# Spare TensorE products around the start-up weight products, with the first input split and the output-bias split moved later

A Trainium2 kernel in raw Bass, reviewed for correctness before it was run.

## The reference

~~~python
import numpy as np
import jax
import jax.numpy as jnp
def _softmax(x, axis=-1):
    return jax.nn.softmax(x, axis=axis)
def _gelu(x):
    return jax.nn.gelu(x, approximate=True)
def _silu(x):
    return jax.nn.silu(x)
def _sigmoid(x):
    return jax.nn.sigmoid(x)
def _layernorm(x, axis=-1, eps=1e-05):
    m = jnp.mean(x, axis=axis, keepdims=True)
    v = jnp.var(x, axis=axis, keepdims=True)
    return (x - m) / jnp.sqrt(v + eps)
def _scatter_add(tgt, idx, src, axis=0):
    return tgt.at[idx].add(src)
def _segment_sum(src, seg, n):
    return jax.ops.segment_sum(src, seg, n)
kernel_name = 'mk_seq_postln_d2_jaxref_r8_fa47ae'
def setup_inputs(seed: int=0):
    np.random.seed(seed)
    _w = jnp.asarray
    def _L0_attn_setup():
        import jax, jax.numpy as jnp
        import numpy as np
        B, L, H, I, K, G = (2, 512, 128, 256, 4, 8)
        EPS = 1e-05
        def _layernorm(x, g, b):
            m = x.mean(-1, keepdims=True)
            v = jnp.var(x, axis=-1, keepdims=True)
            return (x - m) * jax.lax.rsqrt(v + EPS) * g + b
        key = jax.random.key(seed)
        ks = jax.random.split(key, 8)
        s = 0.02
        return {'hidden_states': jax.random.normal(ks[0], (B, L, H), jnp.float32), 'in_proj_w': jax.random.normal(ks[1], (2 * I, H), jnp.float32) * s, 'conv_w': jax.random.normal(ks[2], (I, I // G, K), jnp.float32) * s, 'conv_b': jax.random.normal(ks[3], (I,), jnp.float32) * s, 'ln_g': jnp.ones((I,), jnp.float32), 'ln_b': jnp.zeros((I,), jnp.float32), 'fc_w': jax.random.normal(ks[4], (H, I), jnp.float32) * s, 'fc_b': jnp.zeros((H,), jnp.float32), 'cproj_w': jax.random.normal(ks[5], (I, H), jnp.float32) * s, 'cproj_b': jnp.zeros((I,), jnp.float32), 'out_w': jax.random.normal(ks[6], (H, I), jnp.float32) * s}
    _L0_attn_in = _L0_attn_setup()
    def _L0_ffn_setup():
        import jax, jax.numpy as jnp
        import numpy as np
        TOP_K = 2
        def _route(x2d, gate_w, num_experts, top_k):
            scores = jax.nn.softmax((x2d @ gate_w.T).astype(jnp.float32), axis=1)
            top_scores, sel = jax.lax.top_k(scores, top_k)
            sel_flat = sel.reshape(-1)
            counts = jnp.bincount(sel_flat, length=num_experts)
            order = jnp.argsort(sel_flat, stable=True)
            top_scores_sorted = top_scores.reshape(-1)[order]
            token_idx = order // top_k
            return (top_scores_sorted, token_idx, counts)
        def _grouped_swiglu(xr, w1, w2, w3, eid):
            out = jnp.zeros((xr.shape[0], w2.shape[-1]), dtype=xr.dtype)
            for e in range(w1.shape[0]):
                xe = jnp.where((eid == e)[:, None], xr, 0.0)
                h = jax.nn.silu(xe @ w1[e]) * (xe @ w3[e])
                out = out + h @ w2[e]
            return out
        key = jax.random.key(seed)
        ks = jax.random.split(key, 5)
        bs, slen, dim, hidden, E = (2, 256, 128, 352, 8)
        x = jax.random.normal(ks[0], (bs, slen, dim), dtype=jnp.float32)
        gate_w = jax.random.normal(ks[1], (E, dim), dtype=jnp.float32) * 0.02
        w1 = jax.random.normal(ks[2], (E, dim, hidden), dtype=jnp.float32) * 0.02
        w2 = jax.random.normal(ks[3], (E, hidden, dim), dtype=jnp.float32) * 0.02
        w3 = jax.random.normal(ks[4], (E, dim, hidden), dtype=jnp.float32) * 0.02
        return {'x': x, 'gate_w': gate_w, 'w1': w1, 'w2': w2, 'w3': w3}
    _L0_ffn_in = _L0_ffn_setup()
    def _L1_attn_setup():
        import jax, jax.numpy as jnp
        import numpy as np
        B, N, D = (4, 512, 128)
        H, M = (16, 32)
        DH = D // H
        def _feature_map(t, omega):
            t_omega = jnp.einsum('bhnd,dm->bhnm', t, omega)
            norm_sq = 0.5 * jnp.sum(t * t, axis=-1, keepdims=True)
            return jnp.exp(t_omega - norm_sq)
        key = jax.random.key(seed)
        ks = jax.random.split(key, 6)
        x = jax.random.normal(ks[0], (B, N, D), dtype=jnp.float32)
        Wqkv = jax.random.normal(ks[1], (D, 3 * D), dtype=jnp.float32) * 0.02
        bqkv = jnp.zeros((3 * D,), dtype=jnp.float32)
        Wout = jax.random.normal(ks[2], (D, D), dtype=jnp.float32) * 0.02
        bout = jnp.zeros((D,), dtype=jnp.float32)
        omega = jax.random.normal(ks[3], (DH, M), dtype=jnp.float32)
        return {'x': x, 'Wqkv': Wqkv, 'bqkv': bqkv, 'Wout': Wout, 'bout': bout, 'omega': omega}
    _L1_attn_in = _L1_attn_setup()
    def _L1_ffn_setup():
        import jax, jax.numpy as jnp
        import numpy as np
        D_IN, D_HID = (128, 512)
        def _ternary(key, shape):
            return jax.random.randint(key, shape, -1, 2).astype(jnp.float32)
        def _tlin(x, w, s):
            return jnp.einsum('bsi,oi->bso', x, w) * s
        key = jax.random.key(seed)
        ks = jax.random.split(key, 12)
        inv = lambda fan: 1.0 / np.sqrt(fan).astype(np.float32)
        return {'x': jax.random.normal(ks[0], (4, 256, D_IN), dtype=jnp.float32), 'w1_w': _ternary(ks[1], (D_HID, D_IN)), 'w1_s': jax.random.uniform(ks[2], (D_HID,), dtype=jnp.float32) * inv(D_IN), 'w2_w': _ternary(ks[3], (D_HID, D_IN)), 'w2_s': jax.random.uniform(ks[4], (D_HID,), dtype=jnp.float32) * inv(D_IN), 'h1_w': _ternary(ks[5], (D_HID, D_HID)), 'h1_s': jax.random.uniform(ks[6], (D_HID,), dtype=jnp.float32) * inv(D_HID), 'h2_w': _ternary(ks[7], (D_HID, D_HID)), 'h2_s': jax.random.uniform(ks[8], (D_HID,), dtype=jnp.float32) * inv(D_HID), 'w3_w': _ternary(ks[9], (D_IN, D_HID)), 'w3_s': jax.random.uniform(ks[10], (D_IN,), dtype=jnp.float32) * inv(D_HID)}
    _L1_ffn_in = _L1_ffn_setup()
    _d = {'L0_attn_hidden_states': _L0_attn_in['hidden_states'], 'L0_attn_in_proj_w': _L0_attn_in['in_proj_w'], 'L0_attn_conv_w': _L0_attn_in['conv_w'], 'L0_attn_conv_b': _L0_attn_in['conv_b'], 'L0_attn_ln_g': _L0_attn_in['ln_g'], 'L0_attn_ln_b': _L0_attn_in['ln_b'], 'L0_attn_fc_w': _L0_attn_in['fc_w'], 'L0_attn_fc_b': _L0_attn_in['fc_b'], 'L0_attn_cproj_w': _L0_attn_in['cproj_w'], 'L0_attn_cproj_b': _L0_attn_in['cproj_b'], 'L0_attn_out_w': _L0_attn_in['out_w'], 'L0_ffn_gate_w': _L0_ffn_in['gate_w'], 'L0_ffn_w1': _L0_ffn_in['w1'], 'L0_ffn_w2': _L0_ffn_in['w2'], 'L0_ffn_w3': _L0_ffn_in['w3'], 'L1_attn_Wqkv': _L1_attn_in['Wqkv'], 'L1_attn_bqkv': _L1_attn_in['bqkv'], 'L1_attn_Wout': _L1_attn_in['Wout'], 'L1_attn_bout': _L1_attn_in['bout'], 'L1_attn_omega': _L1_attn_in['omega'], 'L1_ffn_w1_w': _L1_ffn_in['w1_w'], 'L1_ffn_w1_s': _L1_ffn_in['w1_s'], 'L1_ffn_w2_w': _L1_ffn_in['w2_w'], 'L1_ffn_w2_s': _L1_ffn_in['w2_s'], 'L1_ffn_h1_w': _L1_ffn_in['h1_w'], 'L1_ffn_h1_s': _L1_ffn_in['h1_s'], 'L1_ffn_h2_w': _L1_ffn_in['h2_w'], 'L1_ffn_h2_s': _L1_ffn_in['h2_s'], 'L1_ffn_w3_w': _L1_ffn_in['w3_w'], 'L1_ffn_w3_s': _L1_ffn_in['w3_s']}
    _x0 = _d['L0_attn_hidden_states']
    _d['L0_attn_hidden_states'] = jax.random.normal(jax.random.fold_in(jax.random.key(seed), 1), (8, 256, 128), dtype=_x0.dtype)
    del _x0
    return _d
def reference(L0_attn_hidden_states, L0_attn_in_proj_w, L0_attn_conv_w, L0_attn_conv_b, L0_attn_ln_g, L0_attn_ln_b, L0_attn_fc_w, L0_attn_fc_b, L0_attn_cproj_w, L0_attn_cproj_b, L0_attn_out_w, L0_ffn_gate_w, L0_ffn_w1, L0_ffn_w2, L0_ffn_w3, L1_attn_Wqkv, L1_attn_bqkv, L1_attn_Wout, L1_attn_bout, L1_attn_omega, L1_ffn_w1_w, L1_ffn_w1_s, L1_ffn_w2_w, L1_ffn_w2_s, L1_ffn_h1_w, L1_ffn_h1_s, L1_ffn_h2_w, L1_ffn_h2_s, L1_ffn_w3_w, L1_ffn_w3_s):
    def _L0_attn_ref(hidden_states, in_proj_w, conv_w, conv_b, ln_g, ln_b, fc_w, fc_b, cproj_w, cproj_b, out_w):
        import jax, jax.numpy as jnp
        import numpy as np
        B, L, H, I, K, G = (2, 512, 128, 256, 4, 8)
        EPS = 1e-05
        def _layernorm(x, g, b):
            m = x.mean(-1, keepdims=True)
            v = jnp.var(x, axis=-1, keepdims=True)
            return (x - m) * jax.lax.rsqrt(v + EPS) * g + b
        p = hidden_states @ in_proj_w.T
        h, gate = (p[..., :I], p[..., I:])
        gate = jax.nn.silu(gate)
        hc = jnp.transpose(h, (0, 2, 1))
        conv = jax.lax.conv_general_dilated(hc, conv_w, window_strides=(1,), padding=[(K - 1, 0)], feature_group_count=G, dimension_numbers=('NCH', 'OIH', 'NCH'))
        conv = conv + conv_b[None, :, None]
        h = jnp.transpose(conv, (0, 2, 1)) * gate
        residual = h
        hn = _layernorm(h, ln_g, ln_b)
        m = jax.nn.silu(hn @ fc_w.T + fc_b) @ cproj_w.T + cproj_b
        h = m + residual
        return h @ out_w.T
    def _L0_ffn_ref(x, gate_w, w1, w2, w3):
        import jax, jax.numpy as jnp
        import numpy as np
        TOP_K = 2
        def _route(x2d, gate_w, num_experts, top_k):
            scores = jax.nn.softmax((x2d @ gate_w.T).astype(jnp.float32), axis=1)
            top_scores, sel = jax.lax.top_k(scores, top_k)
            sel_flat = sel.reshape(-1)
            counts = jnp.bincount(sel_flat, length=num_experts)
            order = jnp.argsort(sel_flat, stable=True)
            top_scores_sorted = top_scores.reshape(-1)[order]
            token_idx = order // top_k
            return (top_scores_sorted, token_idx, counts)
        def _grouped_swiglu(xr, w1, w2, w3, eid):
            out = jnp.zeros((xr.shape[0], w2.shape[-1]), dtype=xr.dtype)
            for e in range(w1.shape[0]):
                xe = jnp.where((eid == e)[:, None], xr, 0.0)
                h = jax.nn.silu(xe @ w1[e]) * (xe @ w3[e])
                out = out + h @ w2[e]
            return out
        bs, slen, dim = x.shape
        E, top_k = (gate_w.shape[0], TOP_K)
        x2d = x.reshape(bs * slen, dim)
        top_scores, token_idx, counts = _route(x2d, gate_w, E, top_k)
        routed_in = (x2d[token_idx].astype(jnp.float32) * top_scores[:, None]).astype(x.dtype)
        Tr = bs * slen * top_k
        eid = jnp.repeat(jnp.arange(E), counts, total_repeat_length=Tr)
        routed_out = _grouped_swiglu(routed_in, w1, w2, w3, eid)
        out = jnp.zeros((bs * slen, dim), dtype=x.dtype).at[token_idx].add(routed_out)
        return out.reshape(bs, slen, dim)
    def _L1_attn_ref(x, Wqkv, bqkv, Wout, bout, omega):
        import jax, jax.numpy as jnp
        import numpy as np
        B, N, D = (4, 512, 128)
        H, M = (16, 32)
        DH = D // H
        def _feature_map(t, omega):
            t_omega = jnp.einsum('bhnd,dm->bhnm', t, omega)
            norm_sq = 0.5 * jnp.sum(t * t, axis=-1, keepdims=True)
            return jnp.exp(t_omega - norm_sq)
        b, n, d = x.shape
        qkv = x @ Wqkv + bqkv
        q, k, v = jnp.split(qkv, 3, axis=-1)
        def to_heads(t):
            return t.reshape(b, n, H, DH).transpose(0, 2, 1, 3)
        q, k, v = (to_heads(q), to_heads(k), to_heads(v))
        q_prime = _feature_map(q, omega)
        k_prime = _feature_map(k, omega)
        k_sum = jnp.sum(k_prime, axis=2)
        denominator = jnp.einsum('bhnm,bhm->bhn', q_prime, k_sum)[..., None]
        k_v = jnp.einsum('bhnm,bhnd->bhmd', k_prime, v)
        numerator = jnp.einsum('bhnm,bhmd->bhnd', q_prime, k_v)
        out = numerator / (denominator + 1e-06)
        out = out.transpose(0, 2, 1, 3).reshape(b, n, d)
        return out @ Wout + bout
    def _L1_ffn_ref(x, w1_w, w1_s, w2_w, w2_s, h1_w, h1_s, h2_w, h2_s, w3_w, w3_s):
        import jax, jax.numpy as jnp
        import numpy as np
        D_IN, D_HID = (128, 512)
        def _ternary(key, shape):
            return jax.random.randint(key, shape, -1, 2).astype(jnp.float32)
        def _tlin(x, w, s):
            return jnp.einsum('bsi,oi->bso', x, w) * s
        h = jax.nn.silu(_tlin(x, w1_w, w1_s)) * _tlin(x, w2_w, w2_s)
        h = jax.nn.gelu(_tlin(h, h1_w, h1_s), approximate=False)
        h = jax.nn.gelu(_tlin(h, h2_w, h2_s), approximate=False)
        return _tlin(h, w3_w, w3_s)
    x = L0_attn_hidden_states
    x = _layernorm(x + _L0_attn_ref(x, L0_attn_in_proj_w, L0_attn_conv_w, L0_attn_conv_b, L0_attn_ln_g, L0_attn_ln_b, L0_attn_fc_w, L0_attn_fc_b, L0_attn_cproj_w, L0_attn_cproj_b, L0_attn_out_w), axis=-1)
    x = _layernorm(x + _L0_ffn_ref(x, L0_ffn_gate_w, L0_ffn_w1, L0_ffn_w2, L0_ffn_w3), axis=-1)
    x = _layernorm(x + _L1_attn_ref(x, L1_attn_Wqkv, L1_attn_bqkv, L1_attn_Wout, L1_attn_bout, L1_attn_omega), axis=-1)
    x = _layernorm(x + _L1_ffn_ref(x, L1_ffn_w1_w, L1_ffn_w1_s, L1_ffn_w2_w, L1_ffn_w2_s, L1_ffn_h1_w, L1_ffn_h1_s, L1_ffn_h2_w, L1_ffn_h2_s, L1_ffn_w3_w, L1_ffn_w3_s), axis=-1)
    return x
_drawn_inputs = setup_inputs
def setup_inputs(seed=0):
    import zlib
    import numpy as np
    out = dict(_drawn_inputs(seed))
    spreads = {'L0_attn_ln_g': (1.0, 0.2),
     'L0_attn_ln_b': (0.0, 0.1),
     'L0_attn_fc_b': (0.0, 0.1),
     'L0_attn_cproj_b': (0.0, 0.1),
     'L1_attn_bqkv': (0.0, 0.1),
     'L1_attn_bout': (0.0, 0.1)}
    factors = {}
    for name, (base, spread) in spreads.items():
        noise = np.random.default_rng([zlib.crc32(name.encode()), seed]).standard_normal(out[name].shape)
        drawn = base * np.exp(spread * noise) if base else spread * noise
        out[name] = jnp.asarray(drawn.astype(out[name].dtype))
    for name, factor in factors.items():
        out[name] = (out[name] * factor).astype(out[name].dtype)
    return out
~~~

## The kernel before

This version passed the check below.

Parts that the change does not touch are left out, as marked.

~~~python
import numpy as np
import concourse.bass as bass
from concourse import mybir
from contextlib import ExitStack
P = 128
BATCHES, SEQ, D = 8, 256, 128
TOKENS = BATCHES * SEQ
TILES = SEQ // P
INNER, TAPS, GROUPS = 256, 4, 8
PAD = TAPS - 1
GROUP_WIDTH = INNER // GROUPS
EXPERTS, TOP_K, HIDDEN = 8, 2, 352
HIDDEN_TILES = -(-HIDDEN // P)
SLOT_TILES = TOKENS * TOP_K // P + EXPERTS - 1
DUMMY_TILES = EXPERTS - 1
FULL_AFTER = ((4, 9), (6, 6))
AHEAD = sum(n for _, n in FULL_AFTER)
PHASE_ENDS = [b for b, _ in FULL_AFTER] + [TOKENS // 256]
PHASE_TILES = [n for _, n in FULL_AFTER] + [SLOT_TILES - AHEAD]
PHASE_FIRST = [sum(PHASE_TILES[:k]) for k in range(len(PHASE_TILES))]
PHASES = len(PHASE_TILES)
STEP_K = TILES * TOP_K
WIDE = D + 2
AT_SCORE, AT_DEST = D, D + 1
ANSWERS = TOKENS * TOP_K + (EXPERTS + DUMMY_TILES) * P
RING = 11
EARLY_BATCHES = 4
FIRST_TILES = TOKENS // BATCHES * EARLY_BATCHES * TOP_K // P + EXPERTS - 1 - FULL_AFTER[0][1]
FIRST_END = AHEAD + FIRST_TILES
REGION = TOKENS + P
ROWS = EXPERTS * REGION + DUMMY_TILES * P
HEADS, FEATS = 16, 32
HEAD_DIM = D // HEADS
GROUP_HEADS = P // FEATS
HEAD_GROUPS = HEADS // GROUP_HEADS
FF = 512
FF_TILES = FF // P
ATTENTION_STEPS, MLP_LAG = 12, 3
EARLY = 2
FLY = 3
EPS = 1e-5
ROUTE_BANK = (6, 6, 6, 6, 6, 6, 6, 7)
AT_RANK = SEQ + 32
AT_COUNT = AT_RANK + TILES * EXPERTS
TABLE_STEPS = 16
SPLIT_AT = (15, 17, 19, 21, 27, 29, 31, 33)
EXPERTS_AT = {0: (0, 1), 1: (2, 3), 2: (4, 5), 3: (6,), 4: (7,)}
LOW_FIRST = {2: 2, 3: 4, 4: 6, 5: 7}
LOW_LAST = {1: (0, 1), 2: (3,), 3: (5,)}
C_IDENT, C_BEFORE, C_KVMASK = 0, P, 2 * P
C_IOTA = C_KVMASK + 2 * FEATS
C_BASE = C_IOTA + EXPERTS
C_UPTO = C_BASE + EXPERTS
C_TILE = C_UPTO + EXPERTS * EXPERTS
C_ROW = C_TILE + SLOT_TILES
MEMSETS = 5
C_TINY = C_ROW + SLOT_TILES
C_DEST = C_TINY + 1
C_SPLIT = C_DEST + BATCHES * TILES * TOP_K
C_ALL = C_SPLIT + 3
def steps(engine, count, lag, step, ahead=0, first=0, left=0):
    for i in range(first, lag + 1):
        step(i)
    with engine.Fori(lag + 1, count - ahead) as i:
        step(i)
    for i in range(count - ahead, count + lag - left):
        step(i)
def attention(step, first=0, end=ATTENTION_STEPS):
    for s in range(first, end):
        step(s)
def alone(engine, carrier):
    engine.sem_inc(carrier, 1)
def live(n, count):
    return not isinstance(n, int) or 0 <= n < count
def wait(engine, semaphore, value):
    if not isinstance(value, int) or value > 0:
        engine.wait_ge(semaphore, value)
def build(nc, A, out):
    fp32, f32r, bf16 = mybir.dt.float32, mybir.dt.float32r, mybir.dt.bfloat16
    u32, i32 = mybir.dt.uint32, mybir.dt.int32
    ALU, ACT, AX = mybir.AluOpType, mybir.ActivationFunctionType, mybir.AxisListType
    ctx = ExitStack()
    with ctx:
        def sb(name, shape, dt=fp32):
            return ctx.enter_context(nc.sbuf_tensor("sb_" + name, shape, dt))
        def sems(prefix, names):
            return {n: ctx.enter_context(nc.semaphore(f"{prefix}_{n}")) for n in names.split()}
        routed = nc.dram_tensor("routed", [ROWS, WIDE], fp32).ap()
        answers = nc.dram_tensor("answers", [ANSWERS, D], fp32).ap()
# ... lines 90 to 97 left out
        xT_in = sb("xT_in", [P, BATCHES, PAD + SEQ])
        conv_bd = sb("conv_bd", [P, 2, TAPS * P])
        ln_gb = sb("ln_gb", [P, 4])
        fc_b = sb("fc_b", [P, 1])
# ... lines 102 to 111 left out
        ff_in = conv_bd[:, :, :]
        conv_own = conv_bd[:, 0, 0:2 * TAPS * GROUP_WIDTH].rearrange("p (t k) -> p t k", t=2)
        ff_s = sb("ff_s", [P, 4, FF_TILES])
        ff_out_s = sb("ff_out_s", [P, D])
# ... lines 116 to 228 left out
        qp = act1_room[:, 0:HEAD_GROUPS * SEQ].rearrange("p (g t) -> p g t", t=SEQ)
        def over(parts, first, n, k):
            return parts[:, :, :].rearrange("p e c -> p (e c)")[:, first:first + n * k].rearrange("p (n k) -> p n k", k=k)
        x3T_hi, x3T_lo = (over(w, 0, BATCHES, SEQ) for w in (w13_hi, w13_lo))
# ... lines 233 to 244 left out
        ps = ctx.enter_context(nc.psum_tensor("ps", [P, 8, 512], fp32))
# ... lines 246 to 267 left out
        mo_out = [ctx.enter_context(nc.semaphore(f"mo_stored{j}")) for j in range(FLY)]
        mo_in = [ctx.enter_context(nc.semaphore(f"mo_loaded{j}")) for j in range(FLY)]
        at_got = [ctx.enter_context(nc.semaphore(f"at_got{b}")) for b in range(BATCHES)]
# ... lines 271 to 274 left out
        block = ctx.enter_context(nc.Block())
        def loaded(engine, table, first, count, most):
            return nc.values_load_multi_w_load_instructions(table[0:1, bass.ds(first, count)], engines=(engine,),
                                                            min_val=0, max_val=most, skip_runtime_bounds_check_because="the table is built within these bounds")[1]
        @block.sync
        def _(sp):
            for tile, src in ((w_h, "w_h"), (conv_own, "conv_own")):
                sp.dma_start(tile[:, :, :], A[src]).then_inc(ld["front"], 16)
            sp.dma_start(xT_in[:, 0, :], A["xT"][:, 0, :]).then_inc(ld["x_first"], 16)
            for tile, src in ((fc_wT, "fc_wT"), (cproj, "cproj"), (out_wT, "out_wT")):
                sp.dma_start(tile[:, :, :], A[src]).then_inc(ld["conv"], 16)
            sp.dma_start(conv_b[:, :], A["conv_b"]).then_inc(ld["bias"], 16)
            sp.dma_start(const[:, :], A["const"]).then_inc(ld["const"], 16)
# ... lines 288 to 294 left out
            for tile, src in ((qk_w, "qk_w"), (omega, "omega")):
                sp.dma_start(tile[:, :, :], A[src]).then_inc(ld["att"], 16)
            for tile, src in ((qk_b, "qk_b"), (wv, "wv"), (bv, "bv"), (wout, "wout"), (bout, "bout")):
                sp.dma_start(tile[:, :], A[src]).then_inc(ld["att"], 16)
            sp.dma_start(ff_s[:, :, :], A["ff_s"]).then_inc(ld["ff"], 16)
            sp.dma_start(ff_out_s[:, :], A["ff_out_s"]).then_inc(ld["ff"], 16)
            sp.wait_ge(wt["conv_mm"], 2)
            sp.dma_start(ff_in[:, :, :], A["ff_in"]).then_inc(ld["ff"], 16)
            def load_rows(first, count):
                start = loaded(mybir.EngineType.SP, start_t, first, count, ROWS - P)
                for k in range(count):
# ... lines 306 to 310 left out
                    sp.dma_start(routed_row(t), routed[bass.ds(start[k], P), :]).then_inc(mo_in[t % FLY], 16)
            def pads(first, count):
                end = loaded(mybir.EngineType.SP, ends, first, count, EXPERTS * REGION)
                for k in range(count):
# ... lines 315 to 365 left out
        def _(pool):
            pool.memset(ones[:, :], 1.0).then_inc(wt["memset"], 1)
            pool.memset(ones_bf[:, :], 1.0).then_inc(wt["memset"], 1)
            pool.memset(ones_all, 1.0).then_inc(wt["memset"], 1)
            pool.memset(minus_half[:, :], -0.5).then_inc(wt["memset"], 1)
            pool.memset(eps[:, :], EPS).then_inc(wt["memset"], 1)
            def inverse_root(sem_mv, sem, n, mv_, veps_, rstd_, tiles):
# ... lines 373 to 378 left out
                last.then_inc(sem, 1)
            pool.wait_ge(wt["memset"], MEMSETS)
            pool.wait_ge(ld["const"], 16)
            nc.gpsimd.tensor_copy(rows_of[:, :, :, AT_DEST].bitcast(u32),
                                  const[:, C_DEST:C_SPLIT].bitcast(u32).rearrange("p (b r) -> p b r", b=BATCHES)).then_inc(wt["memset"], 1)
            pool.wait_ge(wt["memset"], MEMSETS + 1)
            def scatter(b, some):
                phase = sum(b >= end for end in PHASE_ENDS)
# ... lines 387 to 435 left out
            def scaled_out():
                nc.gpsimd.tensor_tensor(ff_out_w[:, :, :], ff_out[:, :, :],
                                        ff_out_s[:, :].unsqueeze(1).to_broadcast([P, FF_TILES, D]), ALU.mult).then_inc(wt["ff_out"], 1)
            def split_bout(n):
                less = [const[:, C_SPLIT + k:C_SPLIT + k + 1] for k in range(3)]
# ... lines 441 to 550 left out
        def _(act):
            act.dma_start(w_gate[:, :], A["w_gate"]).then_inc(ld["front"], 16)
            for tile, src in ((ln_gb, "ln_gb"), (fc_b, "fc_b"), (cproj_b, "cproj_b"), (gate_wT, "gate_wT")):
                act.dma_start(tile[:, :], A[src]).then_inc(ld["conv"], 16)
            act.wait_ge(wt["memset"], MEMSETS)
            nc.scalar.activation(touched[:, :], ones[:, 0:1], ACT.Silu)
            act.wait_ge(ld["front"], 16 * 3)
            nc.scalar.activation(front_hi[:, TAPS, :], w_gate[:, :], ACT.Copy).then_inc(wt["front_hi"], 1)
            def front_high(t):
                act.wait_ge(wt["conv_mm"], t + 1)
                nc.scalar.activation(front_hi[:, 0:TAPS, t * P:(t + 1) * P].rearrange("p k (g o) -> p k g o", o=GROUP_WIDTH),
                                     front_of(t), ACT.Copy).then_inc(wt["front_hi"], 1)
            def high_part(b):
                if b <= 1:
                    act.wait_ge(ld["x"] if b else ld["x_first"], 16)
                wait(act, g0["front"], b - 1)
                nc.scalar.activation(xT_hi[:, b % 2, :], xT_in[:, b, :], ACT.Copy).then_inc(g0["x_hi"], 1)
            def gate_of(b):
                act.wait_ge(g0["front"], b + 1)
                wait(act, g0["h"], b)
                nc.scalar.activation(gate[:, :, :], front_ps[b % 2][:, :, INNER:], ACT.Silu).then_inc(g0["gate"], 1)
            high_part(0)
            for t in range(2):
                front_high(t)
            high_part(1)
            def x1_of(b):
                act.wait_ge(g0["x1_tr"], b + 1)
                wait(act, g0["logits"], b)
                nc.scalar.activation(x1T[:, :], ps[:, ROUTE_BANK[b], 0:SEQ], ACT.Copy).then_inc(g0["x1T"], 1)
                act.wait_ge(g0["x1"], b + 1)
                nc.scalar.activation(rows_by_k[:, b, :, 1, 0:D], rows_by_k[:, b, :, 0, 0:D], ACT.Copy).then_inc(g0["kept"], 1)
            def mid_of(b):
                act.wait_ge(g0["pre_tr"], b + 1)
                act.wait_ge(wt["small"], 2)
                wait(act, g0["out"], b)
                nc.scalar.activation(mid[:, :], ps[:, 5, SEQ:], ACT.Silu, bias=fc_bias[:, 0:1]).then_inc(g0["mid"], 1)
            def exps_of(b):
                if live(b, BATCHES):
                    act.wait_ge(g0["below"], b + 1)
                    wait(act, g0["score"], b)
                    nc.scalar.activation(exps[:, :, :], below[:, :, :], ACT.Exp).then_inc(g0["exps"], 1)
            def hidden_rows(b):
                act.wait_ge(g0["tr"], b + 1)
                wait(act, g0["out"], b - 1)
                nc.scalar.activation(hT[:, b % 2, :, :].rearrange("p t f -> p (t f)"), ps[:, 4, :], ACT.Copy).then_inc(g0["hT"], 1)
            def conv_step(i):
                if live(i + 1, BATCHES) and i > 0:
                    high_part(i + 1)
                if live(i - 1, BATCHES):
                    hidden_rows(i - 1)
# ... lines 601 to 773 left out
        def _(dve):
            V = nc.vector
            def by_tile(rows):
                return rows.rearrange("p (t d) -> p t d", d=D)
            def split(hi, lo, src, sem_hi, sem_lo, n):
                V.tensor_copy(hi, src).then_inc(sem_hi, 1)
                dve.wait_ge(sem_hi, n)
                V.tensor_tensor(lo, src, hi.bitcast(fp32), ALU.subtract).then_inc(sem_lo, 1)
            def row_sums(src, stats_, tiles, width, sem):
                for t in range(tiles):
                    last = V.bn_stats(stats_[:, t, :], src[:, t * width:(t + 1) * width])
                last.then_inc(sem, 1)
            def row_moments(stats_, mv_, tiles, sem, n):
# ... lines 787 to 790 left out
                last.then_inc(sem, 1)
            def moments(src, stats_, mv_, tiles, width, sem, n):
                row_sums(src, stats_, tiles, width, sem)
                row_moments(stats_, mv_, tiles, sem, n)
            def normalise(dst, src, mv_, rstd_, tiles, width, sem):
                for t in range(tiles):
                    cols = slice(t * width, (t + 1) * width)
                    last = V.tensor_scalar(dst[:, cols], src[:, cols], mv_[:, t, 0:1], rstd_[:, t:t + 1],
                                           ALU.subtract, ALU.mult)
                last.then_inc(sem, 1)
            def normalise_rows(b, src, mv_, rstd_, sem):
                for t in range(TILES):
                    last = V.scalar_tensor_tensor(x_kept[:, b, t, :], src[:, t * D:(t + 1) * D], mv_[:, t, 0:1],
                                                  rstd_[:, t:t + 1].to_broadcast([P, D]), ALU.subtract, ALU.mult)
                last.then_inc(sem, 1)
            V.memset(earlier[:, :, :], 0.0).then_inc(wt["before"], 1)
            V.memset(taken[:, :], 0.0).then_inc(wt["before"], 1)
            V.memset(upto[:, :], 0.0).then_inc(wt["before"], 1)
            V.memset(region_step[:, :], float(REGION)).then_inc(wt["before"], 1)
            V.memset(region_2[:, :], float(REGION)).then_inc(wt["before"], 1)
            V.memset(upto_2[:, :], 0.0).then_inc(wt["before"], 1)
            dve.wait_ge(wt["before"], 6)
            V.memset(region_2[:, EXPERTS - 1:EXPERTS], -float((EXPERTS - 1) * REGION)).then_inc(wt["before"], 1)
            def low_part(b):
                dve.wait_ge(g0["x_hi"], b + 1)
                wait(dve, g0["front"], b - 1)
                V.tensor_tensor(xT_lo[:, b % 2, :], xT_in[:, b, :], xT_hi[:, b % 2, :].bitcast(fp32), ALU.subtract).then_inc(g0["x_lo"], 1)
            dve.wait_ge(wt["front_hi"], 1)
            V.tensor_tensor(front_lo[:, TAPS, :], w_gate[:, :], front_hi[:, TAPS, :].bitcast(fp32), ALU.subtract).then_inc(wt["front_lo"], 1)
            low_part(0)
            for t in range(2):
                dve.wait_ge(wt["front_hi"], t + 2)
                V.tensor_tensor(front_lo[:, 0:TAPS, t * P:(t + 1) * P].rearrange("p k (g o) -> p k g o", o=GROUP_WIDTH), front_of(t),
                                front_hi[:, 0:TAPS, t * P:(t + 1) * P].bitcast(fp32).rearrange("p k (g o) -> p k g o", o=GROUP_WIDTH),
                                ALU.subtract).then_inc(wt["front_lo"], 1)
            dve.wait_ge(ld["conv"], 16 * 7)
            for t in range(2):
                V.tensor_copy(cproj_bb[:, t, :], cproj_b[:, t:t + 1].to_broadcast([P, P])).then_inc(wt["cproj_bb"], 1)
                V.tensor_scalar(fc_g[:, t, :], fc_wT[:, t, :], ln_gb[:, t:t + 1], None, ALU.mult).then_inc(wt["fc_g"], 1)
            dve.wait_ge(ld["const"], 16)
            V.tensor_copy(before[:, :], const[:, C_BEFORE:C_BEFORE + P]).then_inc(wt["before"], 1)
            V.tensor_scalar(base_row[:, :, :], const[:, C_BASE:C_BASE + EXPERTS].unsqueeze(1).to_broadcast([P, TILES, EXPERTS]),
                            ident[:, 0:1], None, ALU.mult).then_inc(wt["before"], 1)
            V.tensor_copy(first_rows[:, :], const[:, C_ROW:C_ROW + max(PHASE_TILES)]).then_inc(wt["before"], 1)
            V.tensor_copy(tiny3[:, :], const[:, C_TINY:C_TINY + 1].to_broadcast([P, 2])).then_inc(at["tiny3"], 1)
            dve.wait_ge(ld["bias"], 16)
            less = [const[:, C_SPLIT + n:C_SPLIT + n + 1] for n in range(3)]
            def split3(parts, src, whole, part, rest, sem):
                if src is not whole:
                    V.tensor_copy(whole, src).then_inc(wt["small"], 1)
                V.tensor_copy(parts, src).then_inc(sem, 1)
                if src is not whole:
                    dve.wait_ge(wt["small"], 3)
                dve.wait_ge(sem, 1)
                V.tensor_scalar(part, parts, less[0], None, ALU.mult).then_inc(sem, 1)
                dve.wait_ge(sem, 2)
                V.tensor_tensor(rest, whole, part, ALU.subtract).then_inc(sem, 1)
                dve.wait_ge(sem, 3)
                V.tensor_copy(parts, rest).then_inc(sem, 1)
                dve.wait_ge(sem, 4)
                V.tensor_scalar(part, parts, less[1], None, ALU.mult).then_inc(sem, 1)
                dve.wait_ge(sem, 5)
                V.tensor_tensor(rest, rest, part, ALU.subtract).then_inc(sem, 1)
                dve.wait_ge(sem, 6)
                V.tensor_scalar(parts, rest, less[2], None, ALU.mult).then_inc(sem, 1)
            whole_b = conv_b[:, :]
            split3(conv_b3[:, :], whole_b, whole_b, b_part, b_rest, wt["conv_b3"])
            def small_weights():
                dve.wait_ge(wt["small_mm"], 4)
                V.scalar_tensor_tensor(fc_g[:, :, :], ps[:, 2, 0:D].unsqueeze(1).to_broadcast([P, 2, D]), -1.0 / INNER, fc_g[:, :, :],
                                       ALU.mult, ALU.add).then_inc(wt["fc_g"], 1)
                V.tensor_copy(mid_out[:, :], ps[:, 4, 0:D]).then_inc(wt["small"], 1)
                V.tensor_tensor(fc_bias[:, :], ps[:, 6, 0:1], fc_b[:, :], ALU.add).then_inc(wt["small"], 1)
                split3(out_b3[:, :], ps[:, 5, 0:D], out_bias, b_part[:, 0:D], b_rest[:, 0:D], wt["out_b3"])
            iota = const[:, C_IOTA:C_IOTA + EXPERTS]
            base = const[:, C_BASE:C_BASE + EXPERTS]
            logits = [ps[:, n, SEQ:SEQ + TILES * EXPERTS].rearrange("p (t e) -> p t e", e=EXPERTS) for n in ROUTE_BANK]
            rank_ps = [ps[:, n, AT_RANK:AT_RANK + TILES * EXPERTS].rearrange("p (t e) -> p t e", e=EXPERTS) for n in ROUTE_BANK]
            def best(b):
                dve.wait_ge(g0["logits"], b + 1)
                alone(dve, carrier["dve"])
                for t in range(TILES):
                    last = V.max(top[:, t, :], logits[b][:, t, :])
                last.then_inc(g0["choice"], 1)
            def best_at(b):
                dve.wait_ge(g0["choice"], 4 * b + 1)
                alone(dve, carrier["dve"])
                for t in range(TILES):
                    last = V.max_index(top_at[:, t, :], top[:, t, :], logits[b][:, t, :])
                last.then_inc(g0["choice"], 1)
                wait(dve, g0["exps"], b)
                V.tensor_tensor(below[:, :, :], top[:, :, :], top[:, :, 0:1].to_broadcast([P, TILES, EXPERTS]),
                                ALU.subtract).then_inc(g0["below"], 1)
            by_choice = chosen[:, :, :].rearrange("p (t k) e -> p t k e", k=TOP_K)
            def mark(b):
                dve.wait_ge(g0["choice"], 4 * b + 2)
                V.tensor_tensor(by_choice, iota.unsqueeze(1).unsqueeze(1).to_broadcast([P, TILES, TOP_K, EXPERTS]),
                                top_at[:, :, 0:TOP_K].unsqueeze(3).to_broadcast([P, TILES, TOP_K, EXPERTS]),
                                ALU.is_equal).then_inc(g0["choice"], 1)
            def mark_both(b):
# ... lines 891 to 909 left out
            def share_tiles(phase):
# ... lines 911 to 915 left out
                dve.wait_ge(tb["step"], at + 3)
                V.tensor_tensor(upto_p[:, :, :], tri, avail[:, :].unsqueeze(1).to_broadcast([P, EXPERTS, EXPERTS]), ALU.mult).then_inc(tb["step"], 1)
                dve.wait_ge(tb["step"], at + 4)
                V.reduce_sum(upto[:, 1:], upto_p[:, :, :], axis=AX.X).then_inc(tb["step"], 1)
# ... lines 920 to 923 left out
            def list_tiles(phase):
                at, n = TABLE_STEPS * phase + 7, PHASE_TILES[phase]
                mine = slice(PHASE_FIRST[phase], PHASE_FIRST[phase] + n)
                dve.wait_ge(tb["step"], at)
                V.tensor_tensor(past[:, 0:n, :], upto[:, 1:].unsqueeze(1).to_broadcast([P, n, EXPERTS]),
                                const[:, C_TILE:C_TILE + n].unsqueeze(2).to_broadcast([P, n, EXPERTS]), ALU.is_le).then_inc(tb["step"], 1)
                V.scalar_tensor_tensor(skip_rows[:, :], share[:, :], -float(P), region_step[:, :], ALU.mult, ALU.add).then_inc(tb["step"], 1)
                dve.wait_ge(tb["step"], at + 2)
                V.tensor_tensor(past_rows[:, 0:n, :], past[:, 0:n, :], skip_rows[:, :].unsqueeze(1).to_broadcast([P, n, EXPERTS]),
                                ALU.mult).then_inc(tb["step"], 1)
                V.reduce_sum(expert_f[:, 0:n], past[:, 0:n, :], axis=AX.X).then_inc(tb["step"], 1)
# ... lines 935 to 958 left out
            def first_steps():
                dve.wait_ge(tb["rest"], 5)
                V.tensor_tensor(upto_p[:, :, :], tri, first_share[:, :].unsqueeze(1).to_broadcast([P, EXPERTS, EXPERTS]), ALU.mult).then_inc(tb["rest"], 1)
                V.tensor_tensor(step_2[:, :], taken[:, 1:], taken[:, 0:2 * EXPERTS], ALU.subtract).then_inc(tb["rest"], 1)
                dve.wait_ge(tb["rest"], 6)
# ... lines 964 to 968 left out
            def share_rest():
# ... lines 970 to 975 left out
                dve.wait_ge(tb["step"], at + 3)
                V.tensor_tensor(upto_p[:, :, :], tri, share[:, :].unsqueeze(1).to_broadcast([P, EXPERTS, EXPERTS]), ALU.mult).then_inc(tb["step"], 1)
                V.scalar_tensor_tensor(step_2[:, EXPERTS:], share[:, :], -float(P), step_2[:, EXPERTS:], ALU.mult, ALU.add).then_inc(tb["step"], 1)
                dve.wait_ge(tb["step"], at + 4)
# ... lines 980 to 991 left out
            def rest_past(at, n, regions):
                dve.wait_ge(g0["tr"], BATCHES)
                dve.wait_ge(tb["step"], at)
                V.tensor_tensor(past_2, upto_2[:, 1:].unsqueeze(1).to_broadcast([P, n, regions]),
                                const[:, C_TILE:C_TILE + n].unsqueeze(2).to_broadcast([P, n, regions]), ALU.is_le).then_inc(tb["step"], 1)
                dve.wait_ge(tb["step"], at + 1)
                V.tensor_tensor(past_rows_2, past_2, step_2[:, :].unsqueeze(1).to_broadcast([P, n, regions]), ALU.mult).then_inc(tb["step"], 1)
            def rest_sums(at, n):
                V.reduce_sum(expert_f[:, 0:n], past_2, axis=AX.X).then_inc(tb["step"], 1)
# ... lines 1001 to 1019 left out
            def weigh(b):
# ... lines 1021 to 1025 left out
                V.tensor_tensor(rows_by_k[:, b, :, :, AT_SCORE], exps[:, :, 0:TOP_K],
                                rdenom[:, :].unsqueeze(2).to_broadcast([P, TILES, TOP_K]), ALU.mult).then_inc(g0["score"], 1)
            def weigh_and_place(b):
                dve.wait_ge(g0["exps"], b + 1)
# ... lines 1030 to 1033 left out
                V.tensor_tensor(rank_of[:, :, :].rearrange("p (t k) e -> p t k e", k=TOP_K), by_choice,
                                rank_ps[b].unsqueeze(2).to_broadcast([P, TILES, TOP_K, EXPERTS]),
                                ALU.mult).then_inc(g0["place"], 1)
                dve.wait_ge(g0["weigh"], 2 * b + 1)
                V.reciprocal(rdenom[:, :], denom[:, :]).then_inc(g0["weigh"], 1)
                V.tensor_tensor(earlier[:, 0, :], earlier[:, 1, :], either[:, 1, :], ALU.add).then_inc(g0["carry"], 1)
                dve.wait_ge(g0["place"], b + 1)
                with nc.allow_low_precision(reason="one term of the sum is a whole number, the rest are zero"):
                    V.reduce_sum(row[:, b, :], rank_of[:, :, :], axis=AX.X).then_inc(g0["row"], 1)
                dve.wait_ge(g0["weigh"], 2 * b + 2)
                V.tensor_tensor(rows_by_k[:, b, :, :, AT_SCORE], exps[:, :, 0:TOP_K],
                                rdenom[:, :].unsqueeze(2).to_broadcast([P, TILES, TOP_K]), ALU.mult).then_inc(g0["score"], 1)
            h_flat = h[:, :, :].rearrange("p t f -> p (t f)")
            def gated(b):
# ... lines 1048 to 1087 left out
                row_moments(stats_h, mv_h, TILES, g0["mv"], b + 1)
            def conv_step(i):
                if live(i - 3, BATCHES):
                    choose(i - 3)
                if live(i - 2, BATCHES):
                    residual(i - 2)
                if live(i + 1, BATCHES):
                    low_part(i + 1)
                if i == 0:
                    small_weights()
                if live(i - 1, BATCHES):
                    scaled_product(i - 1)
                if live(i - 3, BATCHES):
                    weigh_and_place(i - 3)
                if live(i - 2, BATCHES):
                    first_norm(i - 2)
                if i - 2 == PHASE_ENDS[0]:
                    share_tiles(0)
                if i in LOW_FIRST:
                    low_part_of_expert(LOW_FIRST[i])
                gate_and_moments(i)
                for e in LOW_LAST.get(i, ()):
                    low_part_of_expert(e)
                if i - 2 == PHASE_ENDS[0]:
                    list_tiles(0)
            for i in range(BATCHES):
                conv_step(i)
            def low_row(t):
                if live(t, SLOT_TILES):
                    dve.wait_ge(mo["hi"], t + 1)
                    wait(dve, mo["up"], t - FLY + 1)
                    V.tensor_tensor(rT_lo[:, t % FLY, :], ps[:, 0, 0:P], rT_hi[:, t % FLY, :].bitcast(fp32),
                                    ALU.subtract).then_inc(mo["lo"], 1)
            def gated_row(u):
                if live(u, SLOT_TILES):
                    dve.wait_ge(mo["act1"], u + 1)
                    if u == 0:
                        dve.wait_ge(wt["hid_zero"], 1)
                    wait(dve, mo["hid_tr"], u - FLY + 1)
                    V.scalar_tensor_tensor(hid[:, u % FLY, 0:HIDDEN], ps[:, 3 + u % 2, 0:HIDDEN], routed_row(u)[:, AT_SCORE:AT_SCORE + 1],
                                           act1[:, u % FLY, :], ALU.mult, ALU.mult).then_inc(mo["hid"], 1)
            def turned_row(u):
                if live(u, SLOT_TILES):
# ... lines 1131 to 1325 left out
            def low_parts_of_second(b, tiles=range(FF_TILES)):
                for m in tiles:
                    if live(b, BATCHES):
                        n = FF_TILES * b + m
                        dve.wait_ge(ff["g1"], n + 1)
                        if not isinstance(b, int) or b < BATCHES - 1:
                            wait(dve, ff["h2_mm"], FF_TILES * b)
                        hi, lo = g_rooms(b)
# ... lines 1334 to 1375 left out
            low_parts_of_second(0)
            high_parts_of_first(1, (0, 1, 2))
            mlp_first(1, (3,))
            high_parts_of_first(1, (3,))
            shared_low_parts(1)
            mlp_first(2, (0, 1))
            low_x3(6)
            x3_norm(7)
            mlp_first(2, (2, 3))
            low_parts_of_second(1, (0, 1))
            low_x3(7)
            low_parts_of_second(1, (2, 3))
            high_parts_of_first(2)
            steps(dve, BATCHES, MLP_LAG, mlp_step, ahead=1, first=MLP_LAG)
        @block.tensor
        def _(pe):
            mm, transpose = nc.tensor.matmul, nc.tensor.transpose
            def mm3(dst, lhs, rhs, start, stop):
                mm(dst, lhs[0], rhs[0], start=start, stop=False)
                mm(dst, lhs[0], rhs[1], start=False, stop=False)
                return mm(dst, lhs[1], rhs[0], start=False, stop=stop)
            pe.wait_ge(ld["front"], 16 * 3)
            for t in range(2):
                for g in range(P // GROUP_WIDTH):
                    own = slice(g * GROUP_WIDTH, (g + 1) * GROUP_WIDTH)
                    last = mm(ps[:, t * GROUP_HEADS + g, 0:TAPS * GROUP_WIDTH], w_h[own, t, :], conv_own[own, t, :], start=True, stop=True)
                last.then_inc(wt["conv_mm"], 1)
            pe.wait_ge(wt["front_hi"], 3)
            pe.wait_ge(wt["front_lo"], 3)
            def small_weights():
                pe.wait_ge(ld["conv"], 16 * 7)
                for t in range(2):
                    last = mm(ps[:, 4, 0:D], cproj[:, t, :], out_wT[:, t, :], start=t == 0, stop=t == 1)
                last.then_inc(wt["small_mm"], 1)
                for t in range(2):
                    last = mm(ps[:, 6, 0:1], fc_wT[:, t, :], ln_gb[:, 2 + t:3 + t], start=t == 0, stop=t == 1)
                last.then_inc(wt["small_mm"], 1)
                pe.wait_ge(wt["cproj_bb"], 2)
                for t in range(2):
                    last = mm(ps[:, 5, 0:D], cproj_bb[:, t, :], out_wT[:, t, :], start=t == 0, stop=t == 1)
                last.then_inc(wt["small_mm"], 1)
                pe.wait_ge(wt["memset"], MEMSETS)
                pe.wait_ge(wt["fc_g"], 2)
                for t in range(2):
                    last = mm(ps[:, 2, 0:D], ones_all, fc_g[:, t, :], start=t == 0, stop=t == 1)
                last.then_inc(wt["small_mm"], 1)
            def front(b, t, part):
                if t == 0 and part == 0:
                    pe.wait_ge(g0["x_lo"], b + 1)
# ... lines 1425 to 1430 left out
                if part == 0:
                    both = [w[:, PAD:, :].rearrange("p k o -> p (k o)") for w in (front_hi, front_lo)]
                    mm3(dst, x_at(PAD), both, True, False)
                for tap in (0,) if part == 0 else range(1, PAD):
                    mm3(dst[:, 0:INNER], x_at(tap), (front_hi[:, tap, :], front_lo[:, tap, :]), False, False)
                if part == 0:
                    return
                if b == 0 and t == 0:
                    pe.wait_ge(wt["memset"], MEMSETS)
                    pe.wait_ge(wt["conv_b3"], 7)
                last = mm(dst[:, 0:INNER], ones_bf[:, :], conv_b3[:, :], start=False, stop=True)
                if t == TILES - 1:
                    last.then_inc(g0["front"], 1)
# ... lines 1444 to 1456 left out
            def output(b):
# ... lines 1458 to 1460 left out
                for t in range(TILES):
                    dst = ps[:, 7, t * D:(t + 1) * D]
                    mm(dst, mid[:, t * P:(t + 1) * P], mid_out[:, :], start=True, stop=False)
                    mm(dst, ones_bf[:, :], out_b3[:, :], start=False, stop=False)
                    for k in range(2):
                        last = mm(dst, hT[:, b % 2, t, k * P:(k + 1) * P], out_wT[:, k, :], start=False, stop=k == 1)
                last.then_inc(g0["out"], 1)
            def rank_of_rows(b):
# ... lines 1469 to 1471 left out
                dst = ps[:, ROUTE_BANK[b], AT_RANK:AT_RANK + TILES * EXPERTS]
                mm(dst, ones_bf[:, :], base_row[:, :, :].rearrange("p t e -> p (t e)"), start=True, stop=False)
                mm(dst, before[:, :], either[:, :, :].rearrange("p t e -> p (t e)"), start=False, stop=False)
                mm(dst, ones_bf[:, :], earlier[:, :, :].rearrange("p t e -> p (t e)"), start=False, stop=True)\
                    .then_inc(g0["rank_mm"], 1)
            def count_rows(b):
# ... lines 1478 to 1500 left out
            def conv_step(i):
                if i == 1:
                    pe.wait_ge(wt["small"], 3)
                    pe.wait_ge(wt["fc_g"], 3)
                    pe.wait_ge(ld["const"], 16)
# ... lines 1506 to 1520 left out
                if i == 1:
                    pe.wait_ge(wt["out_b3"], 7)
                if live(i - 2, BATCHES):
                    x1_transposes(i - 2)
# ... lines 1525 to 1621 left out
            def odd_weights():
                pe.wait_ge(wt["odd_any"], 2 * FF_TILES + 2)
                pe.wait_ge(mo["hid"], SLOT_TILES)
                mm(ps[0:FEATS, 3, 0:2 * FF_TILES + 1], ones[:, :], odd_any[:, :], start=True, stop=True).then_inc(wt["odd_mm"], 1)
            def x2_transposes(b):
                if live(b, BATCHES):
# ... lines 1628 to 1647 left out
            def keys_or_queries(b, part):
                if live(b, BATCHES):
# ... lines 1650 to 1654 left out
                    mm3(qk_ps(b, part), (qk_hi[:, w, :], qk_lo[:, w, :]),
                        (x2_hi[b % 2], x2_lo[b % 2]), True, True).then_inc(at["qk"], 1)
            group_rows = [slice(g * FEATS, (g + 1) * FEATS) for g in range(HEAD_GROUPS)]
            def key_features(b):
# ... lines 1659 to 1877 left out
def layouts(a):
# ... lines 1879 to 1882 left out
    A = {}
# ... lines 1884 to 1948 left out
def kernel(**inputs):
# ... lines 1950 to 1954 left out
    for name, a in laid.items():
        arrays[f"in_{name}"] = a
        A[name] = nc.dram_tensor(f"in_{name}", a.shape, mybir.dt.from_np(a.dtype), kind="ExternalInput").ap()
    out = nc.dram_tensor("out", [TOKENS, D], mybir.dt.float32, kind="ExternalOutput").ap()
# ... lines 1959 to 1962 left out
~~~

## The change

The change shortens the start of the kernel. TensorE runs constant products while it waits for the first weights and again while the combined conv weights are split, so that its clock is already raised when the first batch arrives. ScalarE and VectorE split the conv weights before the first batch of inputs, because those weights are what TensorE waits for first. The output bias is copied out of PSUM at once, and its three-way bf16 split waits until batch 0 has been gated.

~~~diff
--- before.py
+++ after.py
@@ -37,8 +37,9 @@
 FF_TILES = FF // P
 ATTENTION_STEPS, MLP_LAG = 12, 3
 EARLY = 2
 FLY = 3
+SPARE_AHEAD, SPARE_BEHIND = 8, 10
 EPS = 1e-5
 ROUTE_BANK = (6, 6, 6, 6, 6, 6, 6, 7)
 AT_RANK = SEQ + 32
 AT_COUNT = AT_RANK + TILES * EXPERTS
@@ -568,11 +569,11 @@
             def gate_of(b):
                 act.wait_ge(g0["front"], b + 1)
                 wait(act, g0["h"], b)
                 nc.scalar.activation(gate[:, :, :], front_ps[b % 2][:, :, INNER:], ACT.Silu).then_inc(g0["gate"], 1)
-            high_part(0)
             for t in range(2):
                 front_high(t)
+            high_part(0)
             high_part(1)
             def x1_of(b):
                 act.wait_ge(g0["x1_tr"], b + 1)
                 wait(act, g0["logits"], b)
@@ -816,14 +817,14 @@
                 wait(dve, g0["front"], b - 1)
                 V.tensor_tensor(xT_lo[:, b % 2, :], xT_in[:, b, :], xT_hi[:, b % 2, :].bitcast(fp32), ALU.subtract).then_inc(g0["x_lo"], 1)
             dve.wait_ge(wt["front_hi"], 1)
             V.tensor_tensor(front_lo[:, TAPS, :], w_gate[:, :], front_hi[:, TAPS, :].bitcast(fp32), ALU.subtract).then_inc(wt["front_lo"], 1)
-            low_part(0)
             for t in range(2):
                 dve.wait_ge(wt["front_hi"], t + 2)
                 V.tensor_tensor(front_lo[:, 0:TAPS, t * P:(t + 1) * P].rearrange("p k (g o) -> p k g o", o=GROUP_WIDTH), front_of(t),
                                 front_hi[:, 0:TAPS, t * P:(t + 1) * P].bitcast(fp32).rearrange("p k (g o) -> p k g o", o=GROUP_WIDTH),
                                 ALU.subtract).then_inc(wt["front_lo"], 1)
+            low_part(0)
             dve.wait_ge(ld["conv"], 16 * 7)
             for t in range(2):
                 V.tensor_copy(cproj_bb[:, t, :], cproj_b[:, t:t + 1].to_broadcast([P, P])).then_inc(wt["cproj_bb"], 1)
                 V.tensor_scalar(fc_g[:, t, :], fc_wT[:, t, :], ln_gb[:, t:t + 1], None, ALU.mult).then_inc(wt["fc_g"], 1)
@@ -834,14 +835,10 @@
             V.tensor_copy(first_rows[:, :], const[:, C_ROW:C_ROW + max(PHASE_TILES)]).then_inc(wt["before"], 1)
             V.tensor_copy(tiny3[:, :], const[:, C_TINY:C_TINY + 1].to_broadcast([P, 2])).then_inc(at["tiny3"], 1)
             dve.wait_ge(ld["bias"], 16)
             less = [const[:, C_SPLIT + n:C_SPLIT + n + 1] for n in range(3)]
-            def split3(parts, src, whole, part, rest, sem):
-                if src is not whole:
-                    V.tensor_copy(whole, src).then_inc(wt["small"], 1)
-                V.tensor_copy(parts, src).then_inc(sem, 1)
-                if src is not whole:
-                    dve.wait_ge(wt["small"], 3)
+            def split3(parts, whole, part, rest, sem):
+                V.tensor_copy(parts, whole).then_inc(sem, 1)
                 dve.wait_ge(sem, 1)
                 V.tensor_scalar(part, parts, less[0], None, ALU.mult).then_inc(sem, 1)
                 dve.wait_ge(sem, 2)
                 V.tensor_tensor(rest, whole, part, ALU.subtract).then_inc(sem, 1)
@@ -853,16 +850,19 @@
                 V.tensor_tensor(rest, rest, part, ALU.subtract).then_inc(sem, 1)
                 dve.wait_ge(sem, 6)
                 V.tensor_scalar(parts, rest, less[2], None, ALU.mult).then_inc(sem, 1)
             whole_b = conv_b[:, :]
-            split3(conv_b3[:, :], whole_b, whole_b, b_part, b_rest, wt["conv_b3"])
+            split3(conv_b3[:, :], whole_b, b_part, b_rest, wt["conv_b3"])
             def small_weights():
                 dve.wait_ge(wt["small_mm"], 4)
                 V.scalar_tensor_tensor(fc_g[:, :, :], ps[:, 2, 0:D].unsqueeze(1).to_broadcast([P, 2, D]), -1.0 / INNER, fc_g[:, :, :],
                                        ALU.mult, ALU.add).then_inc(wt["fc_g"], 1)
                 V.tensor_copy(mid_out[:, :], ps[:, 4, 0:D]).then_inc(wt["small"], 1)
                 V.tensor_tensor(fc_bias[:, :], ps[:, 6, 0:1], fc_b[:, :], ALU.add).then_inc(wt["small"], 1)
-                split3(out_b3[:, :], ps[:, 5, 0:D], out_bias, b_part[:, 0:D], b_rest[:, 0:D], wt["out_b3"])
+                V.tensor_copy(out_bias, ps[:, 5, 0:D]).then_inc(wt["small"], 1)
+            def output_bias():
+                dve.wait_ge(wt["small"], 3)
+                split3(out_b3[:, :], out_bias, b_part[:, 0:D], b_rest[:, 0:D], wt["out_b3"])
             iota = const[:, C_IOTA:C_IOTA + EXPERTS]
             base = const[:, C_BASE:C_BASE + EXPERTS]
             logits = [ps[:, n, SEQ:SEQ + TILES * EXPERTS].rearrange("p (t e) -> p t e", e=EXPERTS) for n in ROUTE_BANK]
             rank_ps = [ps[:, n, AT_RANK:AT_RANK + TILES * EXPERTS].rearrange("p (t e) -> p t e", e=EXPERTS) for n in ROUTE_BANK]
@@ -1105,8 +1105,10 @@
                     share_tiles(0)
                 if i in LOW_FIRST:
                     low_part_of_expert(LOW_FIRST[i])
                 gate_and_moments(i)
+                if i == 0:
+                    output_bias()
                 for e in LOW_LAST.get(i, ()):
                     low_part_of_expert(e)
                 if i - 2 == PHASE_ENDS[0]:
                     list_tiles(0)
@@ -1393,14 +1395,21 @@
             def mm3(dst, lhs, rhs, start, stop):
                 mm(dst, lhs[0], rhs[0], start=start, stop=False)
                 mm(dst, lhs[0], rhs[1], start=False, stop=False)
                 return mm(dst, lhs[1], rhs[0], start=False, stop=stop)
+            spare = ps[:, 7, TAPS * GROUP_WIDTH:2 * SEQ]
+            def spare_products(count):
+                for _ in range(count):
+                    mm(spare, ones_bf[:, :], ones_bf[:, 0:1].to_broadcast([P, 2 * SEQ - TAPS * GROUP_WIDTH]), start=True, stop=True)
+            pe.wait_ge(wt["memset"], MEMSETS)
+            spare_products(SPARE_AHEAD)
             pe.wait_ge(ld["front"], 16 * 3)
             for t in range(2):
                 for g in range(P // GROUP_WIDTH):
                     own = slice(g * GROUP_WIDTH, (g + 1) * GROUP_WIDTH)
                     last = mm(ps[:, t * GROUP_HEADS + g, 0:TAPS * GROUP_WIDTH], w_h[own, t, :], conv_own[own, t, :], start=True, stop=True)
                 last.then_inc(wt["conv_mm"], 1)
+            spare_products(SPARE_BEHIND)
             pe.wait_ge(wt["front_hi"], 3)
             pe.wait_ge(wt["front_lo"], 3)
             def small_weights():
                 pe.wait_ge(ld["conv"], 16 * 7)
~~~

## The check

The check is the build for the chip, then a run in the instruction-level simulator with its race detector on. The run must end, and the outputs must be finite and agree with the reference within bounds. The ways it can end:

A. it passes
B. a data race: two accesses to the same memory (SBUF, PSUM or DRAM) that nothing orders, a PSUM bank conflict among them
C. a semaphore race: a wait that different increments can meet, or an increment or clear that is not ordered with a wait and can change what the wait sees
D. deadlock or hang: instructions wait on each other for ever, whether the build finds the cycle, the simulator stops, or the run times out
E. NaN or inf turns up in an output or on the way
F. wrong values: finite, but they differ from the reference by more than the check allows
G. a read of memory that was never written or still holds another tile's data, or an access out of bounds
H. the build refuses the kernel: no space, an operand or instruction that the hardware rules do not allow, or a check of the builder such as low-precision accumulation
I. the chip stops the program with an error

## The review, before the run

**PSUM bank 7, the riskiest place.** The eight conv-weight products go to `ps[:, t * GROUP_HEADS + g, 0:TAPS * GROUP_WIDTH]`, which is columns 0:128 of banks 0 to 7. The product with t=1 and g=3 lies in bank 7. `spare = ps[:, 7, TAPS * GROUP_WIDTH:2 * SEQ]` is columns 128:512 of the same bank on all 128 partitions. No bytes overlap, but the bank and all four quadrants do.

`spare_products(SPARE_AHEAD)` is harmless. It runs before any product that another engine reads, and TensorE completes its matmuls in order.

`spare_products(SPARE_BEHIND)` is different. It is issued just after the matmul that raises `wt["conv_mm"]` to 2. That value releases `act.wait_ge(wt["conv_mm"], t + 1)` for t=1, and ScalarE then reads `front_of(1)`. Its definition is not shown, but it has to cover the t=1 products in banks 4 to 7. VectorE reads `front_of(1)` again after `front_hi` reaches 3.

TensorE's waits for `front_hi` and `front_lo` at 3 stand after the spare products, so they order nothing here. The spare products neither wait on these reads nor signal anything.

The times overlap as well. Ten products of 384 columns take about 10 × 384/1.2 = 3.2 µs cold, or 1.6 µs warm. `front_high(0)` can start at `conv_mm` 1 and handles 512 elements per partition, about 0.6 µs. `front_high(1)` therefore reads bank 7 well inside the spare stretch, and VectorE's reads may fall there too.

The Trainium skill's PSUM page says that two engines on one bank and quadrant collide even at disjoint columns. The version before had no TensorE write in this window: its next writes came after `front_lo` reached 3. A detector that works by bank reports this; one that compares only bytes does not.

**Written bits.** Each spare product has `start=True`, which clears bits over bank 7 but no data. The bank-7 conv product is already a complete group, so its values survive. Later groups in bank 7, such as `output(b)`, begin with their own `start=True`.

**Spare operands.** `ones_bf` is written by GpSimd and covered by `pe.wait_ge(wt["memset"], MEMSETS)`. The output has 512 − 128 = 384 columns, within one bank. Both operands are bf16. The zero-step moving operand is a read; its only risk is a builder rule.

**Moved input split.** ScalarE still raises `front_hi` to 1, 2, 3 and `x_hi` to 1, 2 in the same order. VectorE's `low_part(0)` still waits for `x_hi` 1. TensorE needs `front_hi` 3, `front_lo` 3, then `x_lo` 1. Neither front split needs `x_hi` or `x_lo`, so there is no cycle.

**Bias split counts.** `wt["small"]` still reaches 3: `mid_out`, `fc_bias`, `out_bias`. `out_b3` still reaches 7, with one increment for each of the seven operations of `split3`. The second read of `ps[:, 5, 0:D]` is gone, and the parts now come from the fp32 copy with the same values. `dve.wait_ge(wt["small"], 3)` orders that copy before the split.

**Bias split order.** TensorE waits for `out_b3` 7 in its step 1. VectorE supplies it at the end of step 0, after `gate_and_moments(0)`, which needs the front products and gate of batch 0. No cycle is visible.

**Aliases.** `b_part`, `b_rest` and `out_bias` look like views into shared rooms that are not shown. They now live past `gate_and_moments(0)`. If one overlaps a buffer used there, or one that another engine fills after `g0["mv"]`, that is a second possible race. It cannot be closed from the text.

**Numerics.** The split arithmetic is unchanged, and spare results are never read. Finite ones give finite sums of 128.

The ten products behind the conv weights deserve the least trust.

Chances: A 27%, B 62%, C 1%, D 2%, E 1%, F 2%, G 1%, H 3%, I 1%.

Forecast: B

## The result

The version failed with a data race.

~~~text
PsumBankConflict: PSUM bank conflict (core 0): Activation READ(ps) and the earlier PE WRITE(ps) both use PSUM bank 7, partitions 0-31, and nothing orders them: the earlier instruction is PE instruction #26 and engine Activation is only synchronized with PE instructions through #16. Two engines may not access one 2048-byte PSUM bank within the same 32-partition quadrant at the same time, reads included and whether or not their bytes overlap (here partitions 0-127 on PE and 0-127 on Activation): the bank is one single-ported RAM per partition and the hardware does not arbitrate. On trn2 the NEFF runs to completion and NRT reports TRAINIUM_NC_ERROR_TYPE_PSUM_COLLISION (NRT_EXEC_COMPLETED_WITH_ERR, code 1004), a colliding read can return corrupted data and a colliding Activation or DVE write is mostly dropped; measured for every pairing of a PE write, an Activation read or write and a DVE read or write in one block, clean across quadrants and across banks. Order the two with a semaphore wait, or put them on different banks. (neuron-cc's scheduler fences such pairs, in a pass concourse does not run; Tile serializes the accesses to each PSUM bank.)
Prior Instruction I-3976 :  PE Matmult out=[dt.float32@ps_set+3712:[[4096, 128], [1, 384]]] in=[dt.bfloat16@sb_ones_bf_set:[[128, 128], [0, 384]], dt.bfloat16@sb_ones_bf_set:[[128, 128], [1, 128]]] start_tensor_calc=True stop_tensor_calc=True tile_size=(128, 128) tile_position=(0, 0) 
Current Instruction I-1254 : ACT Activation wait:S[wt_conv_mm]>=2 out=[dt.float32r@sb_front_hi_set+128:[[1280, 128], [256, 4], [1, 128]]] in=[dt.float32@ps_set+2048:[[4096, 128], [32, 4], [512, 4], [1, 32]], 0, 1, 0] func=ActivationFunctionType.Copy  update:S[wt_front_hi]++1
~~~

## The repair

A later version passed the same check. Against the failing version:

~~~diff
--- before.py
+++ after.py
@@ -32,19 +32,19 @@
 HEADS, FEATS = 16, 32
 HEAD_DIM = D // HEADS
 GROUP_HEADS = P // FEATS
 HEAD_GROUPS = HEADS // GROUP_HEADS
 FF = 512
 FF_TILES = FF // P
 ATTENTION_STEPS, MLP_LAG = 12, 3
 EARLY = 2
 FLY = 3
-SPARE_AHEAD, SPARE_BEHIND = 8, 10
+SPARE = (12, 4, 5)
 EPS = 1e-5
 ROUTE_BANK = (6, 6, 6, 6, 6, 6, 6, 7)
 AT_RANK = SEQ + 32
 AT_COUNT = AT_RANK + TILES * EXPERTS
 TABLE_STEPS = 16
 SPLIT_AT = (15, 17, 19, 21, 27, 29, 31, 33)
 EXPERTS_AT = {0: (0, 1), 1: (2, 3), 2: (4, 5), 3: (6,), 4: (7,)}
 LOW_FIRST = {2: 2, 3: 4, 4: 6, 5: 7}
 LOW_LAST = {1: (0, 1), 2: (3,), 3: (5,)}
@@ -1390,31 +1390,33 @@
             high_parts_of_first(2)
             steps(dve, BATCHES, MLP_LAG, mlp_step, ahead=1, first=MLP_LAG)
         @block.tensor
         def _(pe):
             mm, transpose = nc.tensor.matmul, nc.tensor.transpose
             def mm3(dst, lhs, rhs, start, stop):
                 mm(dst, lhs[0], rhs[0], start=start, stop=False)
                 mm(dst, lhs[0], rhs[1], start=False, stop=False)
                 return mm(dst, lhs[1], rhs[0], start=False, stop=stop)
-            spare = ps[:, 7, TAPS * GROUP_WIDTH:2 * SEQ]
-            def spare_products(count):
+            def spare_products(bank, count):
                 for _ in range(count):
-                    mm(spare, ones_bf[:, :], ones_bf[:, 0:1].to_broadcast([P, 2 * SEQ - TAPS * GROUP_WIDTH]), start=True, stop=True)
+                    mm(ps[:, bank, 0:SEQ], ones_bf[:, :], ones_bf[:, 0:1].to_broadcast([P, SEQ]), start=True, stop=True)
             pe.wait_ge(wt["memset"], MEMSETS)
-            spare_products(SPARE_AHEAD)
+            spare_products(7, SPARE[0])
             pe.wait_ge(ld["front"], 16 * 3)
             for t in range(2):
+                if t == 1:
+                    spare_products(7, SPARE[1])
                 for g in range(P // GROUP_WIDTH):
                     own = slice(g * GROUP_WIDTH, (g + 1) * GROUP_WIDTH)
                     last = mm(ps[:, t * GROUP_HEADS + g, 0:TAPS * GROUP_WIDTH], w_h[own, t, :], conv_own[own, t, :], start=True, stop=True)
                 last.then_inc(wt["conv_mm"], 1)
-            spare_products(SPARE_BEHIND)
+            pe.wait_ge(wt["front_lo"], 2)
+            spare_products(0, SPARE[2])
             pe.wait_ge(wt["front_hi"], 3)
             pe.wait_ge(wt["front_lo"], 3)
             def small_weights():
                 pe.wait_ge(ld["conv"], 16 * 7)
                 for t in range(2):
                     last = mm(ps[:, 4, 0:D], cproj[:, t, :], out_wT[:, t, :], start=t == 0, stop=t == 1)
                 last.then_inc(wt["small_mm"], 1)
                 for t in range(2):
                     last = mm(ps[:, 6, 0:1], fc_wT[:, t, :], ln_gb[:, 2 + t:3 + t], start=t == 0, stop=t == 1)
~~~

## Why

The fault is the call `spare_products(SPARE_BEHIND)`, placed after the loop that raises `wt["conv_mm"]`, together with the bank it writes: `spare = ps[:, 7, TAPS * GROUP_WIDTH:2 * SEQ]`.

The conv-weight products fill `ps[:, t * GROUP_HEADS + g, 0:TAPS * GROUP_WIDTH]`, columns 0:128 of bank t·4 + g. For t=1 that is banks 4 to 7. The last of them, in bank 7, raises `conv_mm` to 2. TensorE then goes straight on to ten spare products in columns 128:512 of bank 7, with nothing to wait for.

The value 2 is also what releases ScalarE's `front_high(1)`, through `act.wait_ge(wt["conv_mm"], t + 1)`. The printed operand confirms what it reads. `ps_set+2048` is element 4 · 512, the start of bank 4. The `[512, 4]` step walks banks 4 to 7, and `[32, 4]` with `[1, 32]` covers columns 0:128. The printed TensorE output starts at 3712 = 7 · 512 + 128. The bytes are disjoint, but bank and partitions are shared.

The numbers in the message fit a count of matmuls alone. Eight spare products ahead and eight conv products make 16, which is as far as ScalarE is synchronised. The ten behind are 17 to 26, and the message names 26. None of the ten is ordered with the read. TensorE's waits for `front_hi` and `front_lo` at 3 come after them in code order, too late to help. VectorE's `front_lo` subtraction for t=1 reads `front_of(1)` with the same lack of order; the tool stopped at ScalarE's read first.

After the repair every spare product stands at a place where its bank has no reader.

- `spare_products(7, SPARE[0])` and `spare_products(7, SPARE[1])` write bank 7 before the t=1 conv products. They are therefore before `conv_mm` reaches 2, and TensorE's own order plus that increment put them ahead of `front_high(1)`. While the t==1 group runs, ScalarE and VectorE may already read the t=0 result in banks 0 to 3, which is a different set of banks.
- `pe.wait_ge(wt["front_lo"], 2)` followed by `spare_products(0, SPARE[2])` replaces the ten behind. `front_lo` 1 is the gate weights and 2 is the t=0 split, which itself waited for `front_hi` 2. At that value both engines have finished with banks 0 to 3. The reads still to come, for t=1, are in banks 4 to 7.

Both halves of that second change are needed, by reading (neither half alone was run). The wait with bank 7 would still leave the t=1 reads unordered. Bank 0 without the wait would meet the t=0 reads.

This cures the fault rather than silencing the check, since each pair is now ordered by a semaphore or lies in different banks.

The new product counts and the narrower 256-column output have no part in the cure. The reordered `high_part(0)` and `low_part(0)`, and the bias split moved to `output_bias()`, are left untouched by the repair, and that version passed, so they did not cause this failure.

The evidence does not settle whether the accesses really overlap in time. The message speaks of missing order and calls matmul 26 the earlier instruction.

## On a chip

It can do harm on a chip: the Trainium skill's page "PSUM — Partial Sum Buffer" states that an overlapping TensorE write and ScalarE or VectorE read of one bank and quadrant ends with status 1004 and can return wrong data, disjoint columns included. Here the wrong data would enter the split conv weights `front_hi` or `front_lo`. That the two overlap in time on a chip was not shown.

## The review in hindsight

The review named the cause and chose the right letter. The deciding step was to look past the disjoint columns: "No bytes overlap, but the bank and all four quadrants do." It then noted that the spare products follow the increment that releases the reader, and that TensorE's waits for `front_hi` and `front_lo` "stand after the spare products, so they order nothing here." That is what the tool reported.

One step claims more than is shown. "`front_high(1)` therefore reads bank 7 well inside the spare stretch" rests on estimated durations. The tool's verdict rests on missing order and names the last of the ten products as the earlier instruction. The timing was not needed for the forecast.

The doubt about aliases of `b_part`, `b_rest` and `out_bias` came to nothing: the repaired version keeps the moved split and passed.

## What to carry to other kernels

When filler matmuls are added to keep TensorE busy, list for each PSUM bank they write every other engine that may still read or write it, by bank and quadrant rather than by column. A filler issued after the increment that releases a reader is not ordered with that reader by that increment, even though it follows the producer in TensorE's own order. Check that each filler stands before that increment, with no reader of its bank released by an earlier one, or that TensorE waits until the readers of the chosen bank have finished. Check too that the filler overwrites no result still to be read and that its `start=True` does not fall inside an accumulation group still open in that bank.
